# A change to a kernel

A Trainium2 kernel in raw Bass. Each change is traced through the code before it is run; then its result is given, and at the end why.

## The inputs

From the reference program:

~~~python
kernel_name = 'mk_seq_postln_d1_jaxref_r8_c759ae'
_drawn_inputs = setup_inputs
def setup_inputs(seed: int=0):
    np.random.seed(seed)
    _w = jnp.asarray
    def _L0_attn_setup():
        import jax, jax.numpy as jnp
        import numpy as np
        D_MODEL = 128
        N_HEADS = 16
        WINDOW = 32
        SEQ = 512
        BATCH = 1
        NEG_INF = -1e+30
        key = jax.random.key(seed)
        ks = jax.random.split(key, 5)
        scale = 0.02
        inp = {'x': jax.random.normal(ks[0], (BATCH, SEQ, D_MODEL), jnp.float32)}
        for i, name in enumerate(['Wq', 'Wk', 'Wv', 'Wo']):
            inp[name] = jax.random.normal(ks[1 + i], (D_MODEL, D_MODEL), jnp.float32) * scale
        for name in ['bq', 'bk', 'bv', 'bo']:
            inp[name] = jnp.zeros((D_MODEL,), jnp.float32)
        return inp
    _L0_attn_in = _L0_attn_setup()
    def _L0_ffn_setup():
        import jax, jax.numpy as jnp
        import numpy as np
        B, S, D, E, F, TOP_K = (4, 256, 128, 8, 512, 2)
        key = jax.random.key(seed)
        k0, k1, k2, k3 = jax.random.split(key, 4)
        init = lambda k, shape, fan: (jax.random.normal(k, shape, jnp.float32) / np.sqrt(fan)).astype(jnp.float32)
        return {'x': jax.random.normal(k0, (B, S, D), jnp.float32), 'gate_w': init(k1, (D, E), D), 'w1': init(k2, (E, D, F), D), 'b1': jnp.zeros((E, F), jnp.float32), 'w2': init(k3, (E, F, D), F), 'b2': jnp.zeros((E, D), jnp.float32)}
    _L0_ffn_in = _L0_ffn_setup()
    _d = {'L0_attn_x': _L0_attn_in['x'], 'L0_attn_Wq': _L0_attn_in['Wq'], 'L0_attn_bq': _L0_attn_in['bq'], 'L0_attn_Wk': _L0_attn_in['Wk'], 'L0_attn_bk': _L0_attn_in['bk'], 'L0_attn_Wv': _L0_attn_in['Wv'], 'L0_attn_bv': _L0_attn_in['bv'], 'L0_attn_Wo': _L0_attn_in['Wo'], 'L0_attn_bo': _L0_attn_in['bo'], 'L0_ffn_gate_w': _L0_ffn_in['gate_w'], 'L0_ffn_w1': _L0_ffn_in['w1'], 'L0_ffn_b1': _L0_ffn_in['b1'], 'L0_ffn_w2': _L0_ffn_in['w2'], 'L0_ffn_b2': _L0_ffn_in['b2']}
    _x0 = _d['L0_attn_x']
    _d['L0_attn_x'] = jax.random.normal(jax.random.fold_in(jax.random.key(seed), 1), (32, 256, 128), dtype=_x0.dtype)
    del _x0
    return _d
def setup_inputs(seed=0):
    import zlib
    import numpy as np
    out = dict(_drawn_inputs(seed))
    spreads = {'L0_attn_bq': (0.0, 0.8),
     'L0_attn_bk': (0.0, 0.8),
     'L0_attn_bv': (0.0, 0.1),
     'L0_attn_bo': (0.0, 0.1),
     'L0_ffn_b1': (0.0, 0.1),
     'L0_ffn_b2': (0.0, 0.1)}
    factors = {'L0_attn_Wq': 7.801, 'L0_attn_Wk': 7.443}
    for name, (base, spread) in spreads.items():
        noise = np.random.default_rng([zlib.crc32(name.encode()), seed]).standard_normal(out[name].shape)
        drawn = base * np.exp(spread * noise) if base else spread * noise
        out[name] = jnp.asarray(drawn.astype(out[name].dtype))
    for name, factor in factors.items():
        out[name] = (out[name] * factor).astype(out[name].dtype)
    return out
~~~

## The kernel

This version passes the check below. Parts that the changes do not touch are left out, as marked.

~~~python
import numpy as np
import concourse.bass as bass
from concourse import mybir
from contextlib import ExitStack
U32, I32 = mybir.dt.uint32, mybir.dt.int32
FP32, FP16, BF16 = mybir.dt.float32, mybir.dt.float16, mybir.dt.bfloat16
ALU = mybir.AluOpType
ACT = mybir.ActivationFunctionType
AX = mybir.AxisListType
P = 128
B, S, D = 32, 256, 128
H, HD, WINDOW = 16, 8, 32
TILES = B * S // P
TPB = S // P
NJ = P // WINDOW
KEYS = 2 * WINDOW
HALF = H // 2
UP = 64.0
# ... lines 19 to 21 left out
QT = 4
QUADS = TILES // QT
QS = QT * P
GH, GL = 8, 2
MR = 2 * WINDOW
KC = MR + 3 * GL * HD
VW = HD + 1
VC = 2 * 4 * VW
OC = 2 * VW
# ... lines 31 to 37 stand in the diff
ZEROED = 5
NE, F, TOPK = 8, 512, 2
TOKENS = B * S
NT = 256
NH = NT // P
FC = F // P
REGION = TOKENS + NT
SLOTS = TOKENS * TOPK // NT + NE - 1
ROW = 132
YW = D + NE
C_ID, C_E1 = 128, 129
NOWHERE = float((1 << 20) // TOKENS)
WUP = 256.0
# ... lines 51 to 57 stand in the diff
TAB_W = T_SLOT + 2 * SLOTS
def view(ap, dims, offset=0):
    return bass.AP(tensor=ap.tensor, offset=ap.offset + offset, ap=[ap.ap[0]] + dims)
def reach(eng, sem, n):
    if not isinstance(n, int) or n > 0:
        eng.wait_ge(sem, n)
# ... lines 64 to 67 left out
def ready(k):
    t0, size = BATCHES[k]
    return t0 + size + 2
def urgent(k):
# ... lines 72 to 79 stand in the diff
    ctx = ExitStack()
    with ctx:
        def sb(name, shape, dt=FP32):
            return ctx.enter_context(nc.sbuf_tensor(name, shape, dt))
        def sem(name):
            return ctx.enter_context(nc.semaphore(name))
        stage = sb("stage", [P, P])
        tab = sb("tab", [P, TAB_W])
        tri = sb("tri", [P, P], BF16)
        ones16 = sb("ones16", [P, P], BF16)
# ... lines 90 to 103 left out
        Y = sb("Y", [P, TILES, YW])
# ... lines 105 to 108 left out
        VB = sb("VB", [P, 2, 2, QT * NJ, VC])
# ... lines 110 to 114 left out
        def late(words, pattern, dt=FP32, **sizes):
            a = area[:, taken[0]:taken[0] + words]
            taken[0] += words
            return (a if dt == FP32 else a.bitcast(dt)).rearrange(pattern, **sizes)
        E = sb("E", [P, 2, H * KEYS])
# ... lines 120 to 129 left out
        rstd = sb("rstd", [P, TILES])
        vals = sb("vals", [P, TOPK, TILES])
        idx = sb("idx", [P, TOPK, 8])
        same = sb("same", [P, 8, NE])
        mark = sb("mark", [P, 8, NE])
        rest = sb("rest", [P, 8, NE])
        hot = sb("hot", [P, TOPK, 8, NE])
        hot16 = sb("hot16", [P, 2, 8 * NE], BF16)
        batch_sum = sb("batch_sum", [P, NE])
        carry = sb("carry", [P, 2, NE], BF16)
        where = sb("where", [P, 8, NE])
        picked = sb("picked", [P, TOPK, 8, NE])
        pos = sb("pos", [P, TOPK, TILES], U32)
        padrow = sb("padrow", [P, NH, ROW])
        wall32 = sb("wall", [P, NE * W_ALL // 2])
        wall = wall32[:, :].bitcast(FP16).rearrange("p (e c) -> p e c", e=NE)
# ... lines 146 to 150 left out
        b2raw = sb("b2raw", [64, NE, D])
        ones2 = sb("ones2", [P, P], FP16)
# ... lines 153 to 161 left out
        past = sb("past", [P, NE, SLOTS])
        expert = sb("expert", [P, SLOTS])
        expert_i = sb("expert_i", [P, SLOTS], I32)
        start_f = sb("start_f", [P, 2, SLOTS])
        start_i = sb("start_i", [P, SLOTS], I32)
        wts = sb("wts", [P, TILES, TOPK])
# ... lines 168 to 182 stand in the diff
        zin = late(ZBUFS * TOPK * CH * D, "p (b k n d) -> p b k n d", b=ZBUFS, k=TOPK, n=CH)
        yout = late(YBUFS * CH * D, "p (b n d) -> p b n d", b=YBUFS, n=CH)
        st2 = late(MBUFS * CH * 6, "p (b n d) -> p b n d", b=MBUFS, n=CH)
        mv2 = late(MBUFS * CH * 2, "p (b n d) -> p b n d", b=MBUFS, n=CH)
        rstd2 = late(MBUFS * CH, "p (b n) -> p b n", b=MBUFS)
        var2 = late(MBUFS * CH, "p (b n) -> p b n", b=MBUFS)
        nmr2 = late(MBUFS * CH, "p (b n) -> p b n", b=MBUFS)
        pS = ctx.enter_context(nc.psum_tensor("pS", [P, 2, 512], FP32))
        pT = ctx.enter_context(nc.psum_tensor("pT", [P, 2, 512], FP32))
        pO = ctx.enter_context(nc.psum_tensor("pO", [P, 2, 512], FP32))
        pC = ctx.enter_context(nc.psum_tensor("pC", [P, 512], FP32))
        pM = ctx.enter_context(nc.psum_tensor("pM", [P, 512], FP32))
        m_out = pM[:, 0:YW]
        m_rank = pM[:, 256:256 + 8 * NE]
        xs = nc.dram_tensor("xs", (NE * REGION + NT, ROW), FP32, kind="Internal").ap()
        zs = nc.dram_tensor("zs", (TOPK * TOKENS, D), FP32, kind="Internal").ap()
        proj_in = sem("proj_in")
        consts_in = sem("consts_in")
        masks_in = [sem("masks_in_even"), sem("masks_in_odd")]
        xT_in = [sem(f"xT_in_{n}") for n in range(3)]
# ... lines 203 to 242 left out
        route = sem("route")
        hot16_done = sem("hot16_done")
        carry_done = sem("carry_done")
        rank_full = sem("rank_full")
        rank_read = sem("rank_read")
# ... lines 248 to 258 left out
        count_full = sem("count_full")
# ... lines 260 to 265 left out
        xg_in = [sem(f"xg_in_{n}") for n in range(XBUFS)]
        xgT_full = sem("xgT_full")
        xh_done = sem("xh_done")
# ... lines 269 to 271 left out
        hh_done = sem("hh_done")
        hl_done = sem("hl_done")
        z_full = sem("z_full")
        z_done = sem("z_done")
        dstf_done = sem("dstf_done")
        dst_done = sem("dst_done")
        zs_out = [sem(f"zs_out_{n}") for n in range(ZROWS)]
# ... lines 279 to 296 left out
        def by_twos(eng, step, total):
# ... lines 298 to 301 left out
                for u in range(2):
                    step(i, u)
            for u in range(2):
# ... lines 305 to 311 stand in the diff
        @block.sync
        def _(sp):
            def load_x(g):
                if 0 <= g < QUADS:
                    reach(sp, proj_full, QT * (g - 2))
                    sp.dma_start(xT[:, g % 3, :], xT_in_dram[:, g * QS:(g + 1) * QS]).then_inc(xT_in[g % 3], 16)
                    sp.dma_start(Y[:, g * QT:(g + 1) * QT, 0:D], xt_dram[:, g * QT:(g + 1) * QT, :]).then_inc(y_in[g % 3], 16)
# ... lines 319 to 326 left out
            sp.dma_start(Wox[:, 0:D], wo).then_inc(consts_in, 16)
            sp.dma_start(Wg[:, :], gate_w).then_inc(consts_in, 16)
            sp.dma_start(tab[:, :], c_tab).then_inc(consts_in, 16)
# ... lines 330 to 353 left out
            sp.dma_start(KM_flat[0:MR, 1, :, :], view(c_kmask, [[0, H], [1, WINDOW + QS]])).then_inc(masks_in[1], 16)
            sp.dma_start(Q4[0:MR, 1, :, :], view(c_qhot, [[0, GH], [1, QS]])).then_inc(masks_in[1], 16)
# ... lines 356 to 359 left out
            sp.dma_start(xs[NE * REGION:NE * REGION + NT, :].rearrange("(n p) c -> p n c", p=P), padrow[:, :, :]).then_inc(tail_out, 16)
# ... lines 361 to 369 left out
            for e in range(0, NE, 2):
                row = sp.value_load(pad_i[0:1, e:e + 1], min_val=0, max_val=NE * REGION)
                sp.dma_start(xs[bass.ds(row, NT), :].rearrange("(n p) c -> p n c", p=P), padrow[:, :, :]).then_inc(pads_out, 16)
# ... lines 373 to 375 left out
            def load_rows(s):
                if in_steps(s):
                    row = sp.value_load(start_i[0:1, s:s + 1], min_val=0, max_val=NE * REGION)
                    reach(sp, dstf_done, s - XBUFS + 1)
                    sp.dma_start(xg[:, s % XBUFS, :, :], xs[bass.ds(row, NT), :].rearrange("(n p) c -> p n c", p=P)).then_inc(xg_in[s % XBUFS], 16)
            def load_weights(s):
                if in_steps(s):
                    e = sp.value_load(expert_i[0:1, s:s + 1], min_val=0, max_val=NE - 1)
                    reach(sp, z_full, s - WBUFS + 1)
                    sp.dma_start(wbuf32[:, s % WBUFS, :], wall_words[:, bass.ds(e, 1), :].rearrange("p a c -> p (a c)")).then_inc(wb_in[s % WBUFS], 16)
            load_weights(0)
            load_weights(1)
            for n in range(BODY):
# ... lines 389 to 398 stand in the diff
            zs_t = zs.rearrange("(k p t) d -> p k t d", k=TOPK, p=P)
            def load_chunk(c):
                if in_chunks(c):
# ... lines 402 to 415 left out
        def _(pool):
# ... lines 417 to 423 left out
            pool.memset(VB[:, :, :, :, :], 0.0).then_inc(vb_zero, 1)
            pool.wait_ge(vb_zero, 1)
            for b in range(2):
                pool.memset(view(VB[64 * b:64 * b + 64, 0, b, 0, :], [[2 * QT * NJ * VC, 2], [VW, QT * NJ * 8]], HD), 1.0).then_inc(vb_ones, 1)
# ... lines 428 to 431 left out
            def split_weights(e, n):
# ... lines 433 to 436 left out
                nc.gpsimd.tensor_tensor(up, raw, view(wup[:, :], [[0, F]]), ALU.mult).then_inc(w_up, 1)
# ... lines 438 to 445 left out
            def root_of(k):
                t0, size = BATCHES[k]
# ... lines 448 to 494 left out
        def _(act):
# ... lines 496 to 500 left out
            def split_of(s):
                g, part = s // QT + 1, s % QT
# ... lines 503 to 513 left out
                else:
# ... lines 515 to 518 left out
                    for b in range(2):
                        last = nc.scalar.copy(view(VB[64 * b:64 * b + 64, p, b, n * NJ, :], [[VW, 2 * NJ * 8], [1, HD]]),
# ... lines 521 to 525 left out
            def folded():
                act.wait_ge(setup_mm, 3)
                nc.scalar.copy(Wox[:, D:YW], pO[:, 1, 0:NE]).then_inc(setup_rd, 1)
            def biased():
                act.wait_ge(setup_mm, 4)
                nc.scalar.copy(bias[:, :], pT[:, 0, 0:YW]).then_inc(bias_done, 1)
            def probs(t):
                if live(t):
                    for a in range(2):
                        reach(act, probsT_full, 2 * t + a + 1)
                        reach(act, pv_full, 2 * (t - 1))
                        nc.scalar.copy(PT[:, t % 2, a, :, :].rearrange("p j q -> p (j q)"), pT[:, a, :]).then_inc(probsT_done, 1)
            def exps(t, a):
                if live(t):
                    reach(act, shifted, 2 * t + a + 1)
                    reach(act, probsT_full, 2 * (t - 1))
                    nc.scalar.activation(E[:, t % 2, a * 512:(a + 1) * 512], pS[:, a, :], ACT.Exp, scale=SCORE_SCALE).then_inc(exp_done, 1)
# ... lines 543 to 554 left out
            for e in range(1, NE, 2):
                row = act.value_load(pad_i[0:1, e:e + 1], min_val=0, max_val=NE * REGION)
                act.dma_start(xs[bass.ds(row, NT), :].rearrange("(n p) c -> p n c", p=P), padrow[:, :, :]).then_inc(pads_out, 16)
            act.wait_ge(diff_done, 1)
            nc.scalar.activation(wtmp[:, 1, :], wtmp[:, 0, :], ACT.Exp).then_inc(exp2_done, 1)
            act.wait_ge(exp2_done, 1)
            nc.scalar.activation(wtmp[:, 3, 0:1], wtmp[:, 1, 0:1], ACT.Gelu)
            act.wait_ge(table_done, 1)
# ... lines 563 to 576 stand in the diff
                    reach(act, hl_done, g - 1)
                    for half in range(2):
                        reach(act, h_full, 2 * g + half + 1)
                        for k in range(2):
                            c = 2 * half + k
                            last = nc.scalar.activation(G[:, w, c, :], bank[:, half, k * NT:(k + 1) * NT], ACT.Gelu, scale=1 / (UP * WUP),
                                                        bias=b1_now[:, g % WBUFS, c:c + 1])
                    last.then_inc(gelu_done, 1)
            expert_steps(expert)
            for c in range(CHUNKS + 2):
                if in_chunks(c):
                    u = c % ZBUFS
                    reach(act, z_in[u], 16 * (c // ZBUFS + 1))
                    for n in range(ZA):
                        last = nc.scalar.activation(zin[:, u, 0, n, :], zin[:, u, 0, n, :], ACT.Identity, scale=wts[:, c * CH + n, 0:1])
                    last.then_inc(z0a_done, 1)
                g = c - 2
                if in_chunks(g):
# ... lines 595 to 597 left out
                    for n in range(CH):
                        last = nc.scalar.activation(yout[:, w, n, :], total(g)[:, n * D:(n + 1) * D], ACT.Identity,
                                                    scale=rstd2[:, v, n:n + 1], bias=nmr2[:, v, n:n + 1])
                    last.then_inc(yout_done, 1)
        @block.vector
        def _(dve):
            nc.vector.memset(area[MR:P, :], 0.0).then_inc(km_zero, 1)
            nc.vector.memset(mean_w[:, :], 1.0 / D).then_inc(tables_cast, 1)
            nc.vector.memset(ones_f[:, :], 1.0)
            nc.vector.memset(ones16[:, :], 1.0).then_inc(tables_cast, 1)
            nc.vector.memset(carry[:, :, :], 0.0).then_inc(tables_cast, 1)
            def tables():
                dve.wait_ge(consts_in, 16 * 9)
                nc.vector.tensor_copy(ident16[:, :], ident[:, :]).then_inc(tables_cast, 1)
                nc.vector.tensor_copy(tri[:, :], stage[:, :]).then_inc(tables_cast, 1)
# ... lines 613 to 627 left out
            def chained(ins):
                routes[0] += 1
                ins.then_inc(route, 1)
                dve.wait_ge(route, routes[0])
# ... lines 632 to 636 left out
            def row_max(t, a):
                if live(t):
                    reach(dve, scores_full, 2 * t + a + 1)
                    with nc.allow_low_precision(reason="a shift that numerator and denominator share"):
                        nc.vector.tensor_reduce(out=nmax[:, t % 2, a * HALF:(a + 1) * HALF], in_=pS[:, a, :].rearrange("p (h k) -> p h k", k=KEYS),
                                                axis=AX.X, op=ALU.max, negate=True).then_inc(nmax_done, 1)
            def inverse(t):
                if live(t):
                    reach(dve, pv_full, 2 * (t + 1))
                    nc.vector.reciprocal(rec[:, t % 2, :], view(pO[:, t % 2, :], [[VW, 4 * NJ]], HD)).then_inc(rec_done, 1)
            def normalise(t):
                if live(t):
                    reach(dve, rec_done, t + 1)
                    nc.vector.tensor_tensor(O2[:, t % 2, :, :, :].rearrange("p a j (b d) -> p (a j b) d", d=HD),
                                            view(pO[:, t % 2, :], [[VW, 4 * NJ], [1, HD]]),
                                            view(rec[:, t % 2, :], [[1, 4 * NJ], [0, HD]]), ALU.mult).then_inc(norm_done, 1)
# ... lines 653 to 657 left out
            def split_low(s):
                g, part = s // QT + 1, s % QT
# ... lines 660 to 662 left out
                if part == 0:
                    reach(dve, k_hi, g + 1)
                    nc.vector.scalar_tensor_tensor(out=k_nat[:, p, 1, :], in0=pC[:, :], scalar=kb[:, :], in1=k_nat[:, p, 0, :],
                                                   op0=ALU.add, op1=ALU.subtract).then_inc(k_split, 1)
                elif part == 1:
                    reach(dve, q_hi, g + 1)
                    nc.vector.scalar_tensor_tensor(out=q_nat[:, p, 1, :], in0=pC[:, :], scalar=qb[:, :], in1=q_nat[:, p, 0, :],
                                                   op0=ALU.add, op1=ALU.subtract).then_inc(q_split, 1)
            def spread(t):
                if live(t):
                    reach(dve, r1_done, t + 1)
                    nc.vector.bn_stats(stats[:, t % 2, :], Y[:, t, 0:D]).then_inc(stats_done, 1)
            def moments(t):
                if live(t):
                    reach(dve, stats_done, t + 1)
                    nc.vector.bn_aggr(mv[:, t, :], stats[:, t % 2, :]).then_inc(mv_done, 1)
# ... lines 679 to 685 stand in the diff
                over = lambda column: view(column, [[1, size], [0, NE]])
                chained(nc.vector.tensor_reduce(out=vals[:, 0, t0:t0 + size], in_=logit, axis=AX.X, op=ALU.max))
# ... lines 688 to 708 stand in the diff
                chained(nc.vector.tensor_reduce(out=batch_sum[:, :], in_=hot16[:, k % 2, 0:size * NE].rearrange("p (t e) -> p e t", e=NE),
                                                axis=AX.X, op=ALU.add))
                nc.vector.tensor_tensor(carry[:, (k + 1) % 2, :], carry[:, k % 2, :], batch_sum[:, :], ALU.add).then_inc(carry_done, 1)
            def positions(k):
                t0, size = BATCHES[k]
                reach(dve, rank_full, k + 1)
                nc.vector.tensor_tensor(where[:, 0:size, :], m_rank[:, 0:size * NE].rearrange("p (t e) -> p t e", e=NE),
                                        view(tab[:, T_BASE:T_BASE + NE], [[0, size], [1, NE]]), ALU.add).then_inc(rank_read, 1)
                dve.wait_ge(rank_read, k + 1)
                chained(nc.vector.tensor_tensor(picked[:, :, 0:size, :], hot[:, :, 0:size, :], view(where[:, 0, :], [[0, TOPK], [NE, size], [1, NE]]), ALU.mult))
                with nc.allow_low_precision(reason="whole numbers below 2 ** 24"):
                    nc.vector.tensor_reduce(out=pos[:, :, t0:t0 + size], in_=picked[:, :, 0:size, :], axis=AX.X, op=ALU.add).then_inc(pos_done, 1)
            for s in range(FIRST, LAST):
                for k in range(len(BATCHES)):
                    if ranked(k) + 1 == s:
                        reach(dve, rank_full, k + 1)
                residual(s - 3)
                for k in range(len(BATCHES)):
# ... lines 727 to 731 left out
                normalise(s - 2)
                row_max(s, 1)
                turn(s - 2)
# ... lines 735 to 747 stand in the diff
                            layer_norm(t, k)
                if s == FIRST:
                    tables()
# ... lines 751 to 761 left out
            dve.wait_ge(count_full, 1)
# ... lines 763 to 773 left out
            then(nc.vector.tensor_scalar(step_rows[:, :], nt[:, :], -float(NT), float(REGION), ALU.mult, ALU.add))
            then(nc.vector.tensor_tensor(past[:, :, :], past[:, :, :], view(step_rows[:, :], [[1, NE], [0, SLOTS]]), ALU.mult))
            then(nc.vector.tensor_reduce(out=start_f[:, 0, :], in_=past[:, :, :].rearrange("p e s -> p s e"), axis=AX.X, op=ALU.add))
            then(nc.vector.tensor_tensor(start_f[:, 1, :], start_f[:, 0, :], tab[:, T_SLOT + SLOTS:T_SLOT + 2 * SLOTS], ALU.add))
            nc.vector.tensor_scalar(start_i[:, :], start_f[:, 1, :], float(NE * REGION), None, ALU.min).then_inc(table_done, 1)
            then(nc.vector.tensor_tensor(wtmp[:, 3, :], vals[:, 1, :], vals[:, 0, :], ALU.subtract))
            nc.vector.tensor_tensor(wtmp[:, 0, :], wtmp[:, 3, :], rstd[:, :], ALU.mult).then_inc(diff_done, 1)
            dve.wait_ge(exp2_done, 1)
            then(nc.vector.tensor_scalar(wtmp[:, 2, :], wtmp[:, 1, :], 1.0, None, ALU.add))
            then(nc.vector.reciprocal(wts[:, :, 0], wtmp[:, 2, :]))
# ... lines 784 to 806 stand in the diff
                    nc.vector.tensor_scalar(dst[:, g % DBUFS, :], dst_f[:, w, :], float(TOKENS), None, ALU.mult).then_inc(dst_done, 1)
            expert_steps(expert_low)
            for c in range(CHUNKS + 2):
                if in_chunks(c):
                    u = c % ZBUFS
                    reach(dve, z_in[u], 16 * (c // ZBUFS + 1))
                    for n in range(ZA, CH):
                        last = nc.vector.tensor_scalar(zin[:, u, 0, n, :], zin[:, u, 0, n, :], wts[:, c * CH + n, 0:1], None, ALU.mult)
                    last.then_inc(z0b_done, 1)
                g = c - 1
                if in_chunks(g):
                    v = g % MBUFS
                    reach(dve, sum_full, g + 1)
                    for n in range(CH):
                        last = nc.vector.bn_stats(st2[:, v, n, :], total(g)[:, n * D:(n + 1) * D])
                    last.then_inc(st2_done, 1)
                    reach(dve, st2_done, g + 1)
                    reach(dve, nmr2_done, g - MBUFS + 1)
                    for n in range(CH):
                        last = nc.vector.bn_aggr(mv2[:, v, n, :], st2[:, v, n, :])
                    last.then_inc(mv2_done, 1)
                    reach(dve, mv2_done, g + 1)
                    reach(dve, rstd2_done, g - MBUFS + 1)
                    nc.vector.tensor_scalar(var2[:, v, :], mv2[:, v, :, 1], EPS, None, ALU.add).then_inc(var2_done, 1)
                g = c - 2
                if in_chunks(g):
# ... lines 833 to 835 left out
                    nc.vector.scalar_tensor_tensor(out=nmr2[:, v, :], in0=mv2[:, v, :, 0], scalar=-1.0, in1=rstd2[:, v, :],
                                                   op0=ALU.mult, op1=ALU.mult).then_inc(nmr2_done, 1)
        @block.tensor
        def _(pe):
            def projections(s):
                g, part = s // QT + 1, s % QT
# ... lines 842 to 852 left out
                else:
# ... lines 854 to 857 left out
                    for m in range(2 * NJ):
                        c = n * P + m * WINDOW
                        for b in range(2):
                            for half in range(1 if c else 2):
                                rows = slice(64 * b, 64 * b + 64) if c else slice(64 * b + 32 * half, 64 * b + 32 * half + 32)
                                keys = x_at[:, c - WINDOW:c + WINDOW] if c else x_at[:, 0:WINDOW]
                                last = nc.tensor.matmul(pC[rows, m * 64:(m + 1) * 64], keys, Wv[:, b * 64:(b + 1) * 64],
# ... lines 865 to 880 left out
            def scores(t, a):
                if live(t):
# ... lines 883 to 888 left out
                    for n in range(GH // 2):
                        gh = GH // 2 * a + n
                        for j in range(NJ):
                            c = (t % QT) * P + j * WINDOW
                            last = nc.tensor.matmul(pS[32 * j:32 * j + 32, a, n * GL * KEYS:(n + 1) * GL * KEYS], Q4[0:KC, g % 2, gh, c:c + WINDOW],
                                                    KM[0:KC, g % 2, :, gh, c:c + KEYS], start=n == 0, stop=True, skip_group_check=True)
                    last.then_inc(scores_full, 1)
            def turn_probs(t, a):
                if live(t):
                    reach(pe, exp_done, 2 * t + a + 1)
                    reach(pe, probsT_done, 2 * (t - 1) + a + 1)
                    for hp in range(4):
                        k = 4 * a + hp
                        last = nc.tensor.transpose(view(pT[:, a, :], [[P, NJ], [1, WINDOW]], hp * WINDOW), E[:, t % 2, k * P:(k + 1) * P], ident[:, :])
                    last.then_inc(probsT_full, 1)
            def shift(t, a):
                if live(t):
                    reach(pe, nmax_done, 2 * t + a + 1)
                    nc.tensor.matmul(pS[:, a, :], ident16[:, :], view(nmax[:, t % 2, a * HALF:(a + 1) * HALF], [[1, HALF], [0, KEYS]]),
                                     start=False, stop=True, skip_group_check=True).then_inc(shifted, 1)
            def weigh(t, a):
                if live(t):
# ... lines 911 to 914 left out
                    for j in range(NJ):
                        for hp in range(4):
                            values = view(VB[:, g % 2, 0, (t % QT) * NJ + j, :], [[NJ * QT * VC, 2], [1, VW]], (4 * a + hp) * VW)
                            last = nc.tensor.matmul(pO[32 * hp:32 * hp + 32, t % 2, (a * NJ + j) * OC:(a * NJ + j + 1) * OC],
                                                    PT[:, t % 2, a, j, hp * WINDOW:(hp + 1) * WINDOW], values, start=True, stop=True, skip_group_check=True)
                    last.then_inc(pv_full, 1)
            def project(t):
                if live(t):
# ... lines 923 to 925 left out
                    nc.tensor.matmul(m_out, attnT[:, t % 2, :], Wox[:, :], start=True, stop=False, skip_group_check=True)
                    nc.tensor.matmul(pM[:, D:YW], xT[:, g % 3, c:c + P], Wgc[:, :], start=False, stop=True, skip_group_check=True).then_inc(proj_full, 1)
            def rank(k):
                t0, size = BATCHES[k]
                h16 = hot16[:, k % 2, 0:size * NE]
                reach(pe, hot16_done, k + 1)
                reach(pe, carry_done, k)
                reach(pe, rank_read, k)
                nc.tensor.matmul(m_rank[:, 0:size * NE], tri[:, :], h16, start=True, stop=False, skip_group_check=True)
                for n in range(1, size):
                    nc.tensor.matmul(m_rank[:, n * NE:size * NE], ones16[:, :], h16[:, 0:(size - n) * NE], start=False, stop=False, skip_group_check=True)
                nc.tensor.matmul(m_rank[:, 0:size * NE], ones16[:, :], view(carry[:, k % 2, :], [[0, size], [1, NE]]),
                                 start=False, stop=True, skip_group_check=True).then_inc(rank_full, 1)
            for s in range(FIRST, LAST):
                if s == FIRST + 2:
                    centre()
                if s == FIRST + 3:
                    make_bias()
# ... lines 944 to 956 left out
                for k in range(len(BATCHES)):
                    if ranked(k) + 1 == s:
                        reach(pe, rank_read, k + 1)
                project(s - 2)
                for k in range(len(BATCHES)):
                    if ranked(k) == s:
                        if live(s - 2):
                            reach(pe, r1_done, s - 2)
                        rank(k)
            pe.wait_ge(carry_done, len(BATCHES))
            pe.wait_ge(v_done, 2 * QUADS)
            nc.tensor.matmul(pC[:, 0:NE], ones16[:, :], carry[:, len(BATCHES) % 2, :], start=True, stop=True).then_inc(count_full, 1)
            pe.wait_ge(table_done, 1)
            def expert(s):
                if in_steps(s):
                    reach(pe, xg_in[s % XBUFS], 16 * (s // XBUFS + 1))
                    reach(pe, xl_done, s)
# ... lines 974 to 983 stand in the diff
                    reach(pe, gelu_done, g - 1)
                    for c in range(FC):
                        o = bank[:, c // 2, (c % 2) * NT:(c % 2 + 1) * NT]
                        for m, (part, xp) in enumerate(((0, xh), (0, xl), (1, xh))):
# ... lines 988 to 996 stand in the diff
                    for n in range(NH):
                        o = pO[:, u, n * D:(n + 1) * D]
# ... lines 999 to 1005 stand in the diff
            for c in range(CHUNKS):
                u = c % ZBUFS
                reach(pe, yout_done, c - 3)
                nc.tensor.matmul(total(c), ident[:, :], Y[:, c * CH:(c + 1) * CH, 0:D], start=True, stop=False)
# ... lines 1010 to 1014 left out
def constants():
# ... lines 1016 to 1027 left out
    tab = np.concatenate([(r * TILES + t[None]) / TOKENS, wide(e * REGION), wide(NE - e),
# ... lines 1029 to 1055 left out
~~~

## The check

Each version is built for the chip and then run in the instruction-level simulator with its race detector on. The run must end, and the outputs must be finite and agree with the reference within bounds. A version can fail by a data race, a semaphore race, a deadlock, NaN or inf, wrong values, a read of memory that it has not written, or a refusal by the build. The simulator fills memory that was never written with NaN and refuses most reads of bytes that still belong to an earlier tile. The race detector takes semaphore waits and drains, with what follows from them, as order. Queue order serves between TensorE's matmuls and transposes, except in the row-tile case below; on another engine it does not order a compute instruction's write after an earlier compute instruction's read, whatever the distance. It also counts as data races, when nothing orders them, two engines on one PSUM bank and 32-partition quadrant, reads included; two matmuls from different row tiles of one tiling mode into one bank and quadrant; and two Pool instructions in which different Q7 cores both read or both write the same 16 partitions, the cores being counted from each operand's start partition. A wait on an engine's compute instruction covers its earlier compute instructions. Most reads of SBUF or PSUM bytes last written under another tensor's name are refused, padding included.

## Change 1, to the kernel above

~~~diff
--- before.py
+++ after.py
@@ -31,7 +31,7 @@
 BODY, FILL = 4, 3
 FIRST, LAST = -QT, TILES + 5
 BATCH_SIZES = [8] * 5 + [4] * 4 + [2] * 4
-URGENT = 2
+URGENT, QUICK = 2, 6
 BATCH_START = [sum(BATCH_SIZES[:k]) for k in range(len(BATCH_SIZES))]
 BATCHES = list(zip(BATCH_START, BATCH_SIZES))
 BIG = 1e30
@@ -51,7 +51,8 @@
 BUP = 128.0
 CH = 4
 W_B1, W_B2, W_ALL = 4 * F, 4 * F + 2 * FC, 4 * F + 2 * FC + D
-WBUFS, XBUFS, DBUFS, ZROWS = 4, 3, 4, 3
+WBUFS, XBUFS, DBUFS, ZROWS, HBUFS = 5, 4, 6, 3, 3
+LAG_H, LAG_Z, LAG_O = 2, 4, 5
 CHUNKS = TILES // CH
 ZBUFS, YBUFS, MBUFS, ZA = 4, 3, 3, 2
 T_TOK, T_BASE, T_REV, T_SLOT = 0, TILES, TILES + NE, TILES + 2 * NE
@@ -72,8 +73,12 @@
     return k >= len(BATCHES) - URGENT
 def chosen(k):
     return ready(k) + (0 if urgent(k) else 1)
+def parts(k):
+    if k >= len(BATCHES) - QUICK:
+        return 1
+    return 4 if BATCHES[k][1] > 4 else 2
 def ranked(k):
-    return chosen(k) + (1 if BATCHES[k][1] > 4 else 0)
+    return chosen(k) + parts(k) - (1 if parts(k) == 4 or urgent(k) else 0)
 def build(nc, x, xT_in_dram, wq, wk, wv, wo, bq, bk, bv, bo, gate_w, w1, b1, w2, b2, c_ident, c_kmask, c_qhot, c_tri, c_tab, out):
     xt_dram = x.rearrange("b (t p) d -> p (b t) d", p=P)
     out_t = out.rearrange("b (t p) d -> p (b t) d", p=P)
@@ -168,15 +173,15 @@
         wtmp = sb("wtmp", [P, 4, TILES])
         after_attention = E[:, :, :].rearrange("p b c -> p (b c)")
         xg = after_attention[:, 0:XBUFS * NH * ROW].rearrange("p (b n c) -> p b n c", b=XBUFS, n=NH)
-        xh, xl = (sb(n, [P, 2, NT], FP16) for n in ("xh", "xl"))
-        G = late(2 * FC * NT, "p (b c t) -> p b c t", b=2, c=FC)
-        Hh, Hl = (late(FC * NT, "p (b c t) -> p b c t", FP16, b=2, c=FC) for n in range(2))
+        xh, xl = (sb(n, [P, HBUFS, NT], FP16) for n in ("xh", "xl"))
+        G = VB[:, :, :, :, :].rearrange("p q b n c -> p (q b n c)")[:, 0:2 * FC * NT].rearrange("p (b c t) -> p b c t", b=2, c=FC)
+        Hh, Hl = (late(HBUFS * FC * NT // 2, "p (b c t) -> p b c t", FP16, b=HBUFS, c=FC) for n in range(2))
         before_combine = taken[0]
         wbuf32 = late(WBUFS * W_ALL // 2, "p (b c) -> p b c", b=WBUFS)
         wbuf = wbuf32.rearrange("p b c -> p (b c)").bitcast(FP16).rearrange("p (b c) -> p b c", b=WBUFS)
         b1_now = wbuf32[:, :, W_B1 // 2:W_B2 // 2]
         taken[0] = before_combine
-        dst_f = sb("dst_f", [P, 2, NH])
+        dst_f = sb("dst_f", [P, HBUFS, NH])
         dst = sb("dst", [P, DBUFS, NH], U32)
         zrow = after_attention[:, XBUFS * NH * ROW:XBUFS * NH * ROW + ZROWS * NH * D].rearrange("p (b n d) -> p b n d", b=ZROWS, n=NH)
         taken[0] = 0
@@ -305,7 +310,7 @@
                 step(total // 2, u)
             step(total // 2 + 1, 0)
         def expert_steps(step):
-            for s in range(SLOTS + 3):
+            for s in range(SLOTS + LAG_O + 1):
                 step(s)
         def total(c):
             return (pS, pT)[c % 4 // 2][:, c % 2, :]
@@ -389,10 +394,10 @@
                 sp.wait_ge(rows_out[n], 2 * 16 * CHUNKS)
             sp.wait_ge(pads_out, 16 * NE)
             sp.wait_ge(tail_out, 16)
-            load_rows(0)
-            load_rows(1)
+            for s in range(3):
+                load_rows(s)
             for s in range(SLOTS):
-                load_rows(s + 2)
+                load_rows(s + 3)
                 load_weights(s + 2)
             for n in range(ZROWS):
                 sp.wait_ge(zs_out[n], 16 * NH * ((SLOTS + ZROWS - 1 - n) // ZROWS))
@@ -563,14 +568,14 @@
             def expert(s):
                 if in_steps(s):
                     reach(act, xgT_full, s + 1)
-                    nc.scalar.mul(xh[:, s % 2, :], pC[:, 0:NT], UP).then_inc(xh_done, 1)
-                z = s - 3
+                    nc.scalar.mul(xh[:, s % HBUFS, :], pC[:, 0:NT], UP).then_inc(xh_done, 1)
+                z = s - LAG_O
                 if in_steps(z):
                     u, v = z % 2, z % ZROWS
                     reach(act, z_full, z + 1)
                     reach(act, zs_out[v], 16 * NH * (z // ZROWS))
                     nc.scalar.mul(zrow[:, v, :, :].rearrange("p n d -> p (n d)"), pO[:, u, 0:NH * D], 1 / (UP * WUP)).then_inc(z_done, 1)
-                g = s - 1
+                g = s - LAG_H
                 if in_steps(g):
                     w = g % 2
                     bank = (pS, pT)[w]
@@ -679,7 +684,7 @@
             def layer_norm(t, k):
                 reach(dve, rstd_done, k + 1)
                 nc.vector.tensor_scalar(Y[:, t, 0:D], Y[:, t, 0:D], mv[:, t, 0:1], rstd[:, t:t + 1], ALU.subtract, ALU.mult).then_inc(y_done, 1)
-            def first_choice(k):
+            def first_choice_high(k):
                 t0, size = BATCHES[k]
                 logit = Y[:, t0:t0 + size, D:YW]
                 rev = view(tab[:, T_REV:T_REV + NE], [[0, size], [1, NE]])
@@ -688,21 +693,28 @@
                 chained(nc.vector.tensor_tensor(same[:, 0:size, :], logit, over(vals[:, 0, t0:t0 + size]), ALU.is_equal))
                 chained(nc.vector.tensor_tensor(mark[:, 0:size, :], same[:, 0:size, :], rev, ALU.mult))
                 chained(nc.vector.tensor_reduce(out=idx[:, 0, 0:size], in_=mark[:, 0:size, :], axis=AX.X, op=ALU.max))
+            def first_choice_low(k):
+                t0, size = BATCHES[k]
+                logit = Y[:, t0:t0 + size, D:YW]
+                rev = view(tab[:, T_REV:T_REV + NE], [[0, size], [1, NE]])
+                over = lambda column: view(column, [[1, size], [0, NE]])
                 chained(nc.vector.tensor_tensor(hot[:, 0, 0:size, :], rev, over(idx[:, 0, 0:size]), ALU.is_equal))
                 chained(nc.vector.scalar_tensor_tensor(out=rest[:, 0:size, :], in0=hot[:, 0, 0:size, :], scalar=-BIG, in1=logit,
                                                        op0=ALU.mult, op1=ALU.add))
+                chained(nc.vector.tensor_reduce(out=vals[:, 1, t0:t0 + size], in_=rest[:, 0:size, :], axis=AX.X, op=ALU.max))
+                chained(nc.vector.tensor_tensor(same[:, 0:size, :], rest[:, 0:size, :], over(vals[:, 1, t0:t0 + size]), ALU.is_equal))
             def second_choice(k):
                 t0, size = BATCHES[k]
                 rev = view(tab[:, T_REV:T_REV + NE], [[0, size], [1, NE]])
                 over = lambda column: view(column, [[1, size], [0, NE]])
-                chained(nc.vector.tensor_reduce(out=vals[:, 1, t0:t0 + size], in_=rest[:, 0:size, :], axis=AX.X, op=ALU.max))
-                chained(nc.vector.tensor_tensor(same[:, 0:size, :], rest[:, 0:size, :], over(vals[:, 1, t0:t0 + size]), ALU.is_equal))
                 chained(nc.vector.tensor_tensor(mark[:, 0:size, :], same[:, 0:size, :], rev, ALU.mult))
                 chained(nc.vector.tensor_reduce(out=idx[:, 1, 0:size], in_=mark[:, 0:size, :], axis=AX.X, op=ALU.max))
                 chained(nc.vector.tensor_tensor(hot[:, 1, 0:size, :], rev, over(idx[:, 1, 0:size]), ALU.is_equal))
                 reach(dve, rank_full, k - 1)
                 nc.vector.tensor_tensor(hot16[:, k % 2, 0:size * NE].rearrange("p (t e) -> p t e", e=NE), hot[:, 0, 0:size, :], hot[:, 1, 0:size, :],
                                         ALU.add).then_inc(hot16_done, 1)
+            def tally(k):
+                t0, size = BATCHES[k]
                 nc.vector.tensor_scalar(Y[:, t0:t0 + size, C_E1], idx[:, 0, 0:size], -1.0, float(NE), ALU.mult, ALU.add)
                 nc.vector.tensor_copy(Y[:, t0:t0 + size, C_ID], tab[:, T_TOK + t0:T_TOK + t0 + size])
                 dve.wait_ge(hot16_done, k + 1)
@@ -735,13 +747,15 @@
                 moments(s - 3)
                 split_low(s)
                 for k, (t0, size) in enumerate(BATCHES):
-                    per = 2 if size > 4 else size
                     if chosen(k) == s:
-                        first_choice(k)
-                        if size <= 4:
-                            second_choice(k)
-                    if size > 4 and chosen(k) + 1 == s:
+                        first_choice_high(k)
+                    if chosen(k) + parts(k) // 4 == s:
+                        first_choice_low(k)
+                    if chosen(k) + parts(k) // 2 == s:
                         second_choice(k)
+                    if chosen(k) + parts(k) - 1 == s:
+                        tally(k)
+                    per = size if parts(k) == 1 else 1
                     n = (s - chosen(k)) * per
                     if 0 <= n < size:
                         for t in range(t0 + n, t0 + min(size, n + per)):
@@ -784,23 +798,23 @@
             then(nc.vector.tensor_tensor(wts[:, :, 1], wtmp[:, 1, :], wts[:, :, 0], ALU.mult))
             def expert_low(s):
                 if in_steps(s):
-                    u = s % 2
+                    u = s % HBUFS
                     reach(dve, xgT_full, s + 1)
-                    reach(dve, dst_done, s - 1)
+                    reach(dve, dst_done, s - HBUFS + 1)
                     nc.vector.scalar_tensor_tensor(out=dst_f[:, u, :], in0=xg[:, s % XBUFS, :, C_E1], scalar=expert[:, s:s + 1],
                                                    in1=xg[:, s % XBUFS, :, C_ID], op0=ALU.not_equal, op1=ALU.add).then_inc(dstf_done, 1)
                     reach(dve, xh_done, s + 1)
                     nc.vector.scalar_tensor_tensor(out=xl[:, u, :], in0=pC[:, 0:NT], scalar=UP, in1=xh[:, u, :],
                                                    op0=ALU.mult, op1=ALU.subtract).then_inc(xl_done, 1)
-                g = s - 1
+                g = s - LAG_H
                 if in_steps(g):
-                    w = g % 2
-                    flat = lambda h: h[:, w, :, :].rearrange("p c t -> p (c t)")
+                    w, v = g % HBUFS, g % 2
+                    flat = lambda h, n: h[:, n, :, :].rearrange("p c t -> p (c t)")
                     reach(dve, gelu_done, g + 1)
-                    reach(dve, z_full, g - 1)
-                    nc.vector.tensor_scalar(flat(Hh), flat(G), UP, None, ALU.mult).then_inc(hh_done, 1)
+                    reach(dve, z_full, g - HBUFS + 1)
+                    nc.vector.tensor_scalar(flat(Hh, w), flat(G, v), UP, None, ALU.mult).then_inc(hh_done, 1)
                     reach(dve, hh_done, g + 1)
-                    nc.vector.scalar_tensor_tensor(out=flat(Hl), in0=flat(G), scalar=UP, in1=flat(Hh),
+                    nc.vector.scalar_tensor_tensor(out=flat(Hl, w), in0=flat(G, v), scalar=UP, in1=flat(Hh, w),
                                                    op0=ALU.mult, op1=ALU.subtract).then_inc(hl_done, 1)
                     reach(dve, zs_out[(g - DBUFS) % ZROWS], 16 * NH * ((g - DBUFS) // ZROWS + 1) if g >= DBUFS else 0)
                     reach(dve, dstf_done, g + 1)
@@ -974,10 +988,10 @@
                     for n in range(NH):
                         last = nc.tensor.transpose(pC[:, n * P:(n + 1) * P], xg[:, s % XBUFS, n, 0:D], ident[:, :])
                     last.then_inc(xgT_full, 1)
-                g = s - 1
+                g = s - LAG_H
                 if in_steps(g):
-                    w = g % 2
-                    bank = (pS, pT)[w]
+                    w = g % HBUFS
+                    bank = (pS, pT)[g % 2]
                     wts1 = wbuf[:, g % WBUFS, 0:2 * F].rearrange("p (m f) -> p m f", m=2)
                     reach(pe, wb_in[g % WBUFS], 16 * (g // WBUFS + 1))
                     reach(pe, xl_done, g + 1)
@@ -988,9 +1002,9 @@
                             last = nc.tensor.matmul(o, wts1[:, part, c * P:(c + 1) * P], xp[:, w, :], start=m == 0, stop=m == 2)
                         if c % 2:
                             last.then_inc(h_full, 1)
-                z = s - 2
+                z = s - LAG_Z
                 if in_steps(z):
-                    u = z % 2
+                    u, v = z % 2, z % HBUFS
                     wts2 = wbuf[:, z % WBUFS, 2 * F:4 * F].rearrange("p (m c d) -> p m c d", m=2, c=FC)
                     reach(pe, hl_done, z + 1)
                     reach(pe, z_done, z - 1)
@@ -999,7 +1013,7 @@
                         nc.tensor.matmul(o, ones2[:, :], wbuf[:, z % WBUFS, W_B2:W_ALL], start=True, stop=False)
                         for c in range(FC):
                             for hp, part in ((Hh, 0), (Hh, 1), (Hl, 0)):
-                                last = nc.tensor.matmul(o, hp[:, u, c, n * P:(n + 1) * P], wts2[:, part, c, :],
+                                last = nc.tensor.matmul(o, hp[:, v, c, n * P:(n + 1) * P], wts2[:, part, c, :],
                                                         start=False, stop=(c == FC - 1 and part == 0 and hp is Hl))
                     last.then_inc(z_full, 1)
             expert_steps(expert)
~~~

### Trace

1. Hunks in order.
   - Adds `QUICK = 6`.
   - Slot counts become WBUFS 5, XBUFS 4, DBUFS 6, HBUFS 3, with lags LAG_H 2, LAG_Z 4, LAG_O 5.
   - Adds `parts(k)` and changes `ranked(k)`.
   - xh/xl get 3 slots. G moves onto VB. Hh/Hl get 3 slots. wbuf is relaid. dst_f gets 3 slots.
   - `expert_steps` runs longer, and SP preloads three row blocks.
   - ACT expert lags change.
   - Routing is split into `first_choice_high/low`, `second_choice` and `tally`, and its DVE schedule is rewritten.
   - `expert_low` and PE expert indices and lags change.

2. Space. G needs 2·4·256 = 2048 words, and VB has 2·2·16·72 = 4608 fp32 words per partition. xg takes 4·2·132 = 1056 and zrow 3·2·128 = 768, so 1824 of E's 2048 words are used. Hh and Hl take 1536 words each and wbuf 5·1092 = 5460, which makes 8532 words against 8464 before. The size of `area` is left out. One 16-bit copy of `KM_flat` would be 2·16·544/2 = 8704 words, which would hold it. xh and xl grow by 1 KiB together. The SBUF total cannot be formed.

3. G over VB: can ACT write G while PE still reads values? The gelu waits for `h_full`. PE issues those matmuls after every `weigh`, and matmuls complete in program order, so the wait covers the old reads. The tensor name is VB for both uses. G slots: ACT writes g%2 after `reach(act, hl_done, g - 1)`, so step g-2 has been read by DVE. Closed.

4. xh/xl with three slots. The write for s=3 reuses slot 0, which PE's h(0) reads at PE step 2. Transpose(3) is issued at step 3, and `reach(act, xgT_full, s + 1)` covers the earlier h(0). DVE takes the same wait. DVE's own read of xh is covered because transpose(3) waits for `xl_done >= 3`. pC is protected by that same wait.

5. Hh/Hl: `reach(dve, z_full, g - HBUFS + 1)` at g=3 asks for 1, so z(0) is finished. dst_f: at s=3 `dst_done >= 1` holds back the reuse. wbuf: load 5 waits for `z_full >= 1`. xg: load 4 waits for `dstf_done >= 1`, itself behind transpose(0). dst: g=6 waits for scatter 0. Banks pS/pT wait for gelu(g-2), and pO waits for z(z-2). The Pool lines that read dst are left out.

6. Expert progress, middle step s=10. PE does transpose 10, h(8), z(6). z(6) needs hl(6) from DVE step 8 and z(4) evacuated at ACT step 9. ACT step 9 needs z_full for 4, from PE step 8, and h(7), from PE step 9. SP iteration 8 issues rows 11, then waits `z_full >= 6` for weights 10, which is z(5) at PE step 9. Everything points backwards. The last trip is s = SLOTS+5, where every `in_steps` is false. No cycle here.

7. Routing table. The 13 batches start at 0, 8, 16, 24, 32 (size 8), 40, 44, 48, 52 (size 4) and 56, 58, 60, 62 (size 2). `chosen` for k=0 is 11, with parts 4 and ranked 14. k=5: chosen 47, parts 2, ranked 49. k=6: 51, ranked 53. k=7: 55, ranked 56. k=8: 59, ranked 60. k=9: 61, ranked 62. k=10: ready 62, chosen 63, not urgent, ranked 63+1-0 = 64. k=11: ready 64, urgent, chosen 64, ranked 64+1-1 = 64. k=12: 66, ranked 66. Batches 10 and 11 now share PE step 64; before they were at 63 and 64.

8. Split phases. For k=0, high runs at 11, low at 12, second at 13 and tally at 14. For parts 2, high and low run at s, second and tally at s+1. For parts 1 all run in one step in order. same/mark/rest/idx are not used by another batch in between. For k=0 `layer_norm` takes one tile per step: 8 steps from 11 to 18, with batch 1 starting at 19. It writes only `0:D`, not the logit columns.

9. What protects carry? `tally(k)` writes `carry[:, (k + 1) % 2, :]`, while `rank(k-1)` reads `carry[:, (k-1) % 2, :]`, the same slot. The write therefore needs `rank_full >= k`. `second_choice(k)` asks only `reach(dve, rank_full, k - 1)`. `tally` itself waits for `hot16_done` and its own `route`. The hunk joins directly to the printed batch_sum and carry lines, so nothing is hidden inside `tally`. Besides the same wait in `positions(k)`, the other source is the loop top, `if ranked(k) + 1 == s: reach(dve, rank_full, k + 1)`.

10. Run that for each late batch. k=8: tally at 59, rank(7) awaited at 57. k=9: tally 61, awaited at 61, at the top. k=10: tally 63, awaited 63. k=12: tally 66, awaited 65. k=11: tally at 64, but rank(10) is awaited only at 65. At DVE step 64 the strongest printed rank wait is `rank_full >= 10`, meaning rank(9). So `tally(11)` writes carry[0] while PE's rank(10) reads carry[0] through its final matmul.

11. Could another wait order them? PE issues rank(10) after project(62) at step 64. DVE step 64 handles residual(61), normalise(62), turn(62) and moments(61), whose PE producers precede project(62). In the other direction rank(10) waits `carry_done >= 10`, which precedes tally(11)'s increment to 12. Lines 727 to 731 are left out. A `positions(10)` there at step 64 would wait for rank(10), behind project(62), which needs turn(62) printed later in the same DVE step, so positions cannot sit at that step. The pair stays unordered.

12. A second consequence. rank(11) asks `reach(pe, rank_read, k)` with 11, given by positions(10). At DVE step 65 the loop top asks rank_full 11 and then 12, before `residual` and before any positions call. 12 needs rank(11), which needs positions(10). PE and DVE wait on each other, so the run cannot end even apart from the race.

13. Weighing. The expert pipeline, including the riskiest alias G on VB, is closed by `h_full` and `hl_done`. The shared value 64 of `ranked(10)` and `ranked(11)` gives two certain faults. The unordered carry[0] write and read occur at step 64. The mutual wait bites at the top of DVE step 65, after both carry accesses can have run. The race is met earlier in execution, so the forecast is a data race on `carry`. The hang stands next, should the detector report only after a finished run.

Verdict before the run: it fails with a data race (chance of passing: 4 in 100).

### Result

The version failed with a data race.

~~~text
RaceCondition: Single-core race (core 0)
WRITE(carry) without proper synchronization with prior op READ(carry) which is PE instruction #5515, but this WRITE is only synchronized with PE instructions through #5470.
Prior Instruction I-16358 :  PE Matmult out=[dt.float32@pM_set+256:[[512, 128], [1, 16]]] in=[dt.bfloat16@carry_set:[[16, 128], [0, 2], [1, 8]], dt.bfloat16@ones16_set:[[128, 128], [1, 128]]] start_tensor_calc=False stop_tensor_calc=True tile_size=(128, 128) tile_position=(0, 0)  update:S[rank_full]++1
Current Instruction I-8011 : DVE TensorTensor wait:S[route]>=154 out=[dt.bfloat16@carry_set:[[16, 128], [1, 8]]] in=[dt.bfloat16@carry_set+8:[[16, 128], [1, 8]], dt.float32@batch_sum_set:[[8, 128], [1, 8]]] op=AluOpType.add  update:S[carry_done]++1
~~~

## Trying a fix

Steps 9 to 11 found it. The message's WRITE is `tally(11)`'s DVE add into `carry[:, 0, :]`; PE #5515 is `rank(10)`'s final matmul, and #5470 is as far as DVE's waits reach. `ranked(10)` must be 63, so that the wait at the top of step 64 covers it.

~~~diff
--- before.py
+++ after.py
@@ -79,5 +79,5 @@
     return 4 if BATCHES[k][1] > 4 else 2
 def ranked(k):
-    return chosen(k) + parts(k) - (1 if parts(k) == 4 or urgent(k) else 0)
+    return chosen(k) + parts(k) - (1 if parts(k) == 4 or k >= len(BATCHES) - URGENT - 1 else 0)
 def build(nc, x, xT_in_dram, wq, wk, wv, wo, bq, bk, bv, bo, gate_w, w1, b1, w2, b2, c_ident, c_kmask, c_qhot, c_tri, c_tab, out):
     xt_dram = x.rearrange("b (t p) d -> p (b t) d", p=P)
~~~

The last four ranks become 62, 63, 64 and 66. DVE step 64 then awaits `rank_full >= 11` before `tally(11)`, and step 65 awaits only 12, so the mutual wait of step 12 goes as well. Batches 9 and 10 are now one step apart, which needs `positions(9)` early in DVE step 63; left-out lines likely place it there. The expert phase, not yet reached, and the batch 4 and 5 overlap in `layer_norm` remain the risks. Chance of passing: 77 in 100.

The patched version passed the check.

The run confirms that the patched version has neither the race nor a hang; it was not run on a chip. The patch cures the fault: the wait for `rank(10)` again precedes `tally(11)`. It gives up the extra step between tally and rank for batch 10. The forecast's place for `positions(9)` was a guess at left-out lines, which the pass bears out. The overlap of batches 4 and 5 in `layer_norm` raised nothing.

## Why change 1 failed

The deciding rule is the check's: a write after another engine's read needs a wait that covers the read. Before the change `ranked(10)` was 63, so the loop top of DVE step 64 supplied that wait ahead of the write.

A chip could be harmed (not run). The Trainium skill's architecture overview has engines run independently, ordered only by semaphores, so `rank(10)` could read the later sum.

The trace in hindsight. Steps 9 to 11 decided it: slot arithmetic, then the batch table, then the search for another wait. The result settles the doubt of step 11 that left-out lines might order the pair.

Step 12's mutual wait was not seen, since the race was reported first. In the patched version `positions(10)` can run in DVE step 64, before the wait for 12 at step 65.

Step 8 cleared same, mark, rest and idx but left out `hot`. In the failing version `first_choice_low(11)` overwrites the single `hot` at step 64, before `positions(10)` can read it. The patched version lets that read come first, so a single buffer is enough. Steps 2, 5, 11 and 12 partly rest on left-out lines.

To carry over. When a change moves pipeline stages by a formula, tabulate the stage number for every item where the formula's cases meet. Where two items share a step, recheck each double-buffered slot, each single buffer, and each wait that relied on their being one step apart.
